# A change to a kernel

A Trainium2 kernel in raw Bass. Each change is traced through the code before it is run; then its result is given, and at the end why.

## The inputs

The reference program's inputs, by name, type and shape:

~~~text
x: float32 [4096, 256]
src: int32 [65536]
dst: int32 [65536]
edge_attr_16: float32 [65536, 16]
edge_weight: float32 [65536]
L0_gnn_vn_emb0: float32 [256]
L0_gnn_We: float32 [5, 16, 256]
L0_gnn_be: float32 [5, 256]
L0_gnn_W1: float32 [5, 256, 512]
L0_gnn_b1: float32 [5, 512]
L0_gnn_W2: float32 [5, 512, 256]
L0_gnn_b2: float32 [5, 256]
L0_gnn_bn_g: float32 [5, 256]
L0_gnn_bn_b: float32 [5, 256]
L0_gnn_bn_m: float32 [5, 256]
L0_gnn_bn_v: float32 [5, 256]
L0_gnn_Wv1: float32 [4, 256, 256]
L0_gnn_bv1: float32 [4, 256]
L0_gnn_vn_g: float32 [4, 256]
L0_gnn_vn_b: float32 [4, 256]
L0_gnn_vn_m: float32 [4, 256]
L0_gnn_vn_v: float32 [4, 256]
L0_gnn_Wv2: float32 [4, 256, 256]
L0_gnn_bv2: float32 [4, 256]
L1_gnn_W_rel: float32 [256, 256]
L1_gnn_b_rel: float32 [256]
L1_gnn_W_root: float32 [256, 256]
L1_gnn_gamma: float32 [256]
L1_gnn_beta: float32 [256]
L2_gnn_W: float32 [256, 256]
L2_gnn_att_src: float32 [8, 32]
L2_gnn_att_dst: float32 [8, 32]
L2_gnn_bias: float32 [256]
L3_gnn_W1: float32 [256, 256]
L3_gnn_b1: float32 [256]
L3_gnn_W2: float32 [256, 256]
L3_gnn_b2: float32 [256]
L3_gnn_W3: float32 [256, 256]
L3_gnn_b3: float32 [256]
~~~

## The kernel

This version passes the check below. Parts that the changes do not touch are left out, as marked.

~~~python
import numpy as np
import concourse.bass as bass
from concourse import mybir
from contextlib import ExitStack
F32 = mybir.dt.float32
I32 = mybir.dt.int32
ALU = mybir.AluOpType
ACT = mybir.ActivationFunctionType
AX = mybir.AxisListType
P = 128
N = 4096
D = 256
# ... lines 13 to 16 left out
HEADS = 8
# ... lines 18 to 28 left out
GW = D + HEADS
AW = D + HEADS + 1
RW = AW + 3
# ... lines 32 to 35 left out
def build(nc, x, src, dst, edge_attr, edge_weight, vn_emb0, We, be, W1, b1, W2, b2, bn_g, bn_b, bn_m, bn_v,
# ... lines 37 to 39 left out
    with ctx:
# ... lines 41 to 51 left out
        H = sb("H", [P, NB * D])
        AGG = sb("AGG", [P, NB * AW])
        Y = sb("Y", [P, NB * D])
# ... lines 55 to 58 left out
        S = sb("S", [P, U, P])
# ... lines 60 to 87 left out
        tab = sb("tab", [P, 2, GW])
# ... lines 89 to 93 left out
        stats = sb("stats", [P, NB, 6])
# ... lines 95 to 154 left out
        f_tab, f_stored = sem("f_tab"), sem("f_stored")
# ... lines 156 to 196 left out
        def copied(o, i):
            return nc.vector.tensor_scalar(o, i, 1.0, None, ALU.mult)
# ... lines 199 to 247 left out
        def weighted_pass(k, loads, first_pe, first_dve):
            def block_of(t, b, pitch=D):
                return t[:, bass.ds(b * pitch, D)]
            def a_block(b):
                return nc.s_assert_within(b, 0, NB - 1, skip_runtime_bounds_check_because="a block of the octet")
            with nc.Block() as block:
# ... lines 254 to 260 left out
                def _(pe):
# ... lines 262 to 311 left out
                    for b in range(NB):
# ... lines 313 to 316 left out
                        nc.tensor.matmul(psV[:, 0:D], ones[:, :], Y[:, D * b:D * b + D],
                                         start=(b == 0), stop=(b == NB - 1))
                @block.scalar
                def _(act):
                    act.reg_mov(nw_act, 1)
                    def root(m, b):
                        act.wait_ge(w_turned, m)
                        nc.scalar.copy(tin[:, 1, :], block_of(H, b)).then_inc(w_rooted, 1)
# ... lines 325 to 347 left out
                def _(dve):
                    nc.vector.memset(AGG[:, :], 0.0)
# ... lines 350 to 357 left out
                    def add_sums():
                        a = block_of(AGG, last(), AW)
                        return nc.vector.tensor_tensor(a, a, psA[:, 0:D], ALU.add)
                    def put_in(m, b):
                        dve.wait_ge(w_turned, m)
                        copied(tin[:, 0, :], block_of(AGG, b, AW)).then_inc(w_in, 1)
                    def finish(m, b):
                        dve.wait_ge(w_result, m)
                        nc.vector.tensor_tensor(block_of(Y, b), psO[:, 0:D], bias_row[:, :], ALU.add
# ... lines 367 to 403 left out
        def message_pass(l, loads, loads_behind, first_work, w2, own_loads, next_be):
            Hc, Hn = (H, Y) if l % 2 == 0 else (Y, H)
            tmp = shared[:, 8 * D:9 * D]
            def block_of(t, b, pitch=D):
                return t[:, bass.ds(b * pitch, D)]
            def a_block(b):
                return nc.s_assert_within(b, 0, NB - 1, skip_runtime_bounds_check_because="a block of the octet")
            with nc.Block() as block:
# ... lines 412 to 510 left out
                def _(act):
                    nc.scalar.copy(whole(AGG, D, AW), whole(Hc)).then_inc(sums_start, 1)
# ... lines 513 to 527 left out
                    def move(n, b1, b2):
                        act.wait_ge(f_tab, n)
                        if next_be is not None:
                            act.dma_start(tables[(l + 1) % 2][bass.ds(b2 * P, P), :], tab[:, 0, 0:D]
                                          ).then_inc(f_stored, 16)
                        else:
                            act.dma_start(tab[:, 0, 0:D], x[bass.ds(b1 * P, P), :]).then_inc(f_stored, 16)
                    def norm_step(b):
                        if next_be is None:
                            k = act.snap(nn_act)
                            act.wait_ge(n_tab, k)
                            act.dma_start(tables[(l + 1) % 2][bass.ds(b * P, P), :], tab[:, 1, 0:D]
# ... lines 540 to 576 left out
                    else:
# ... lines 578 to 581 left out
                        act.dma_start(tables[(l + 1) % 2][(NB - 1) * P:NB * P, :], tab[:, 1, 0:D]
# ... lines 583 to 590 left out
                def _(dve):
# ... lines 592 to 601 left out
                    def add_sums():
                        a = block_of(AGG, last(), AW)
# ... lines 604 to 607 left out
                    def put_in(n, b):
                        dve.wait_ge(f_turned, n)
                        copied(tin[:, 0, :], block_of(AGG, b, AW)).then_inc(f_in, 1)
                    def normalise(b):
                        k = dve.snap(nn_dve)
                        hn = block_of(Hn, b)
# ... lines 614 to 616 left out
                        nc.vector.tensor_scalar(hn, hn, mv[:, 0, 0:1], rstd[:, 0:1], ALU.subtract, ALU.mult)
                        dve.drain()
                        dve.wait_ge(n_stored, k * 16)
                        copied(tab[:, 1, 0:D], hn).then_inc(n_tab, 1)
                        dve.drain()
                        dve.reg_add(nn_dve, nn_dve, 1)
                    def finish(n, b, before):
                        hn = block_of(Hn, b)
                        if next_be is None:
                            normalise(before)
                        if next_be is not None:
                            nc.vector.scalar_tensor_tensor(hn, tmp, 0.0, block_of(Hc, b), ALU.max, ALU.add)
                            dve.drain()
                            dve.wait_ge(f_stored, n * 16)
                            nc.vector.tensor_tensor(tab[:, 0, 0:D], hn, next_be[:, :], ALU.add).then_inc(f_tab, 1)
                            nc.vector.tensor_tensor(hn, hn, vn[:, :], ALU.add)
                        else:
                            nc.vector.tensor_tensor(hn, tmp, block_of(Hc, b), ALU.add)
                            dve.drain()
                            dve.wait_ge(f_stored, n * 16)
                            nc.vector.tensor_tensor(hn, hn, tab[:, 0, 0:D], ALU.add).then_inc(f_tab, 1)
                            dve.drain()
                            nc.vector.bn_stats(stats[:, 0, :], hn)
                            dve.drain()
                            nc.vector.bn_aggr(mv[:, 0, :], stats[:, 0, :]).then_inc(n_in, 1)
# ... lines 642 to 701 left out
        def conv_pass(n, k, bias, w, loads=None):
            final = n == 2
            def block_of(t, b, pitch=D):
                return t[:, bass.ds(b * pitch, D)]
            def a_block(b):
                return nc.s_assert_within(b, 0, NB - 1, skip_runtime_bounds_check_because="a block of the octet")
            with nc.Block() as block:
# ... lines 709 to 742 left out
                                    if u % 4 == 0:
                                        pe.wait_ge(onehot_ready, c + u + 4)
                                    ins = nc.tensor.matmul(psA[:, 0:D], S[:, u, :], ring[:, q, 0:D],
                                                           start=(u == 0), stop=(u == U - 1))
                                    if u == 0 and first:
                                        ins.then_inc(octet_free, 1)
                                    if u % 4 == 3:
                                        ins.then_inc(onehot_used, 4)
                                pe.reg_add(npe, npe, U)
                            unit(True)
                            with pe.If(cnt > 1):
                                with pe.Fori(1, cnt):
                                    m = pe.snap(nf_pe)
                                    unit(False)
                                    if not final:
                                        turn(m)
                                        result(m)
                                    pe.reg_add(nf_pe, nf_pe, 1)
                    if not final:
                        m = pe.snap(nf_pe)
                        turn(m)
                        result(m)
                        pe.drain()
                        pe.sem_inc(f_turned, 1)
                        pe.sem_inc(f_result, 1)
                    pe.reg_add(nf_pe, nf_pe, 2)
                @block.scalar
                def _(act):
                    nc.scalar.copy(whole(AGG, D, AW), whole(Y)).then_inc(sums_start, 1)
                    act.reg_mov(done_act[0], 0)
                    act.reg_mov(done_act[1], 0)
                    def copy(m):
                        if final:
                            act.wait_ge(f_in, m)
                            nc.scalar.activation(rstd[:, 0:1], mv[:, 0, 1:2],
                                                 ACT.Sqrt, bias=eps[:, 0:1]).then_inc(f_copied, 1)
                        else:
                            act.wait_ge(f_turned, m + 1)
                            nc.scalar.activation(tT[:, 0, :], psT[:, 0:D], ACT.Relu).then_inc(f_copied, 1)
                    def move(m, b):
                        act.wait_ge(f_tab, m)
                        act.dma_start((out if final else tables[(n + 1) % 2])[bass.ds(b * P, P), :], tab[:, 0, 0:D]
                                      ).then_inc(f_stored, 16)
                    with act.Fori(0, NG) as i:
                        for ob in range(OB):
                            lo, cnt = span_of(act, OB * i + ob)
                            next_indices(act, k, i, ob)
                            with act.If(cnt > 1):
                                with act.Fori(1, cnt) as j:
                                    m = act.snap(nf_act)
                                    copy(m)
                                    move(m, a_block(act.snap(done_act[0])))
                                    act.reg_mov(done_act[0], a_block(lo + j - 1))
                                    act.reg_add(nf_act, nf_act, 1)
                    m = act.snap(nf_act)
                    copy(m)
                    move(m, a_block(act.snap(done_act[0])))
                    if not final:
                        act.drain()
                        act.sem_inc(f_copied, 1)
                    move(m + 1, NB - 1)
                    act.reg_add(nf_act, nf_act, 2)
                    act.wait_ge(f_stored, act.snap(nf_act) * 16)
                    act.sem_inc(loads_seen, 1)
                @block.vector
                def _(dve):
                    nc.vector.memset(psA[:, 0:D], 0.0)
                    dve.reg_mov(last_blk, 0)
                    dve.reg_mov(done_dve[0], 0)
                    if final:
                        nc.vector.tensor_tensor(whole(H), whole(H), over(bias), ALU.add)
                    dve.drain()
                    dve.wait_ge(sums_start, L + n + 1)
                    def last():
                        return a_block(dve.snap(last_blk))
                    def dinv_of(b):
                        return dinv[:, bass.ds(b, 1)]
                    def add_sums():
                        a = block_of(AGG, last(), AW)
                        return nc.vector.tensor_tensor(a, a, psA[:, 0:D], ALU.add)
# ... lines 823 to 831 stand in the diff
                            dve.wait_ge(f_turned, m)
                            nc.vector.scalar_tensor_tensor(tin[:, 0, :], a, dinv_of(b), bias, ALU.mult, ALU.add
                                                           ).then_inc(f_in, 1)
                    def finish(m, b):
                        if final:
                            dve.wait_ge(f_copied, m)
# ... lines 838 to 844 stand in the diff
                            dve.wait_ge(f_result, m)
                            nc.vector.tensor_scalar(block_of(Y, b), psO[:, 0:D], dinv_of(b), None, ALU.mult
                                                    ).then_inc(f_used, 1)
                            dve.drain()
                            dve.wait_ge(f_stored, m * 16)
                            copied(tab[:, 0, 0:D], block_of(Y, b)).then_inc(f_tab, 1)
                    with dve.Fori(0, NG) as i:
                        for ob in range(OB):
                            h = OB * i + ob
                            lo, cnt = span_of(dve, h)
                            def unit(blk):
                                c = dve.snap(nd)
                                one_hots(dve, h, blk, c, 0)
                                dve.wait_ge(onehot_used, c + U)
                                dve.wait_ge(unit_added, c + U)
                                add_sums().then_inc(unit_added, U)
                                one_hots(dve, h, blk, c, 1)
                                dve.reg_add(nd, nd, U)
                            unit(lo)
                            dve.reg_mov(last_blk, lo)
                            with dve.If(cnt > 1):
                                with dve.Fori(1, cnt) as j:
                                    m = dve.snap(nf_dve)
                                    b = a_block(lo + j)
                                    unit(b)
                                    dve.drain()
                                    finish(m, a_block(dve.snap(done_dve[0])))
                                    put_in(m, last())
                                    dve.reg_mov(done_dve[0], last_blk)
                                    dve.reg_mov(last_blk, b)
                                    dve.reg_add(nf_dve, nf_dve, 1)
                                    dve.drain()
                    c = dve.snap(nd)
                    m = dve.snap(nf_dve)
                    dve.wait_ge(onehot_used, c + U)
                    dve.wait_ge(unit_added, c + U)
                    add_sums()
                    dve.drain()
                    finish(m, a_block(dve.snap(done_dve[0])))
                    dve.drain()
                    put_in(m, last())
                    finish(m + 1, last())
                    dve.drain()
                    if not final:
                        dve.sem_inc(f_in, 1)
                    dve.reg_add(nf_dve, nf_dve, 2)
        def attention_pass(k, loads):
            W = 3 * 2 * HEADS
            W2 = 2 * HEADS
            PW = 3 * HEADS + 1
            found = small[:, 0:U * W2].rearrange("p (u h) -> p u h", u=U)
            zeros = stk_f[:, 3 * U * P // 2:2 * U * P].bitcast(BF16)[:, 0:U * W]
            turnedS = [psE[:, 512 * g:512 * g + 256].bitcast(BF16) for g in range(2)]
            sT, dT = psE[:, 1024:1024 + P], psE[:, 1024 + P:1024 + 2 * P]
            runT, lastT = psE[:, 1536:1536 + P], psE[:, 1536 + P:1536 + 2 * P]
            GT, DT = GTp[:, P:2 * P], DTp[:, P:2 * P]
            AR = 2 * U
            hot_sets = [flat(t[:, :, :]).bitcast(BF16).rearrange("p (u e) -> p u e", u=U) for t in (tin, tT, tT2)]
            offsets = [small2[:, U * n:U * n + U] for n in range(3)]
            picks_b = scale_row[:, 0:MT * PW // 2].bitcast(BF16).rearrange("p (t w) -> p t w", w=PW)
            rest_f = flat(picks[:, :, :])[:, 0:P].rearrange("p (t h) -> p t h", h=HEADS)
            FLAG = 2.0 ** 126
            shift_now, shift_new, decay = vn[:, :], be_in[:, :], be_row[:, :]
            am, ad = flat(a_max[:, :, :]), flat(a_dst[:, :, :])
            def heads(t):
                return t.rearrange("p (b h) -> p b h", h=HEADS)
            def high(ap):
                halves = ap.bitcast(BF16).rearrange("p (e two) -> p e two", two=2)
                return halves[:, :, 1:2].rearrange("p e o -> p (e o)")
            def sums_bank(eng, c):
                start = nc.s_assert_within((c & U) * (512 // U), 0, 512,
                                           skip_runtime_bounds_check_because="0 or 512")
                return psAT[:, bass.ds(eng.snap(start), AW)]
            def in_range(b):
                return nc.s_assert_within(b, 0, NB - 1, skip_runtime_bounds_check_because="a block of the octet")
            def step_on(i, n):
                if isinstance(i, int):
                    return i + n
                return nc.s_assert_within(i + n, 0, NG - 1, skip_runtime_bounds_check_because="below NG") if n else i
            def ahead(i, ob, by, work):
# ... lines 925 to 936 left out
            with nc.Block() as block:
# ... lines 938 to 981 left out
                def _(pe):
# ... lines 983 to 1049 left out
                    def step(i, ob, picking):
                        h = OB * i + ob
                        n = 2 * (i + 1) + ob
                        def sums(c, first, u0, u1):
                            bank = sums_bank(pe, c)
                            for u in range(u0, u1):
# ... lines 1056 to 1060 left out
                                ins = nc.tensor.matmul(bank, S_att[ob if first else OB][:, u, :],
                                                       ring[:, AR + U * (ob % 2) + u, 0:AW],
# ... lines 1063 to 1193 left out
                def _(dve):
# ... lines 1195 to 1198 left out
                    nc.vector.tensor_copy(a_max[:, :, :], whole(AGG, HEADS, AW, D))
                    nc.vector.memset(psT[:, 0:AW], 0.0)
# ... lines 1201 to 1213 left out
                    def scan(n):
# ... lines 1215 to 1218 left out
                        with dve.If(uns > 0):
# ... lines 1220 to 1222 left out
                            with dve.Fori(1, P) as s:
                                nc.vector.tensor_tensor(pen[:, :], DT, DTp[:, bass.ds(P - s, P)], ALU.is_equal)
                                dve.drain()
                                nc.vector.tensor_scalar(pen[:, :], pen[:, :], 1.0, BIG, ALU.subtract, ALU.mult)
# ... lines 1227 to 1233 left out
                                nc.vector.tensor_tensor(last[:, :], last[:, :], pen[:, :], ALU.mult)
                                dve.drain()
                        with dve.Else():
# ... lines 1237 to 1239 left out
                            nc.vector.tensor_scalar(pen[:, :], pen[:, :], -BIG, None, ALU.mult)
# ... lines 1241 to 1243 left out
                        nc.vector.tensor_tensor(run[:, :], run[:, :], last[:, :], ALU.mult).then_inc(runs_ready, 1)
                        number(n + 1)
                    def split_picks(n):
# ... lines 1247 to 1250 left out
                        nc.vector.tensor_scalar(picks_b[:, :, PW - 1:PW],
                                                lastT.rearrange("p (t h) -> p t h", h=HEADS)[:, :, 0:1],
                                                FLAG, None, ALU.mult)
# ... lines 1254 to 1290 left out
                    def new_shift():
                        nc.vector.tensor_tensor(shift_new, am, ad, ALU.add)
                        dve.drain()
                        nc.vector.scalar_tensor_tensor(shift_new, shift_new, 0.2, shift_new, ALU.mult, ALU.max)
# ... lines 1295 to 1300 left out
                    def rescale(i):
# ... lines 1302 to 1306 left out
                        def unit(b, first):
                            f = decay[:, bass.ds(b * HEADS, HEADS)]
                            a = AGG[:, bass.ds(b * AW, D)].rearrange("p (h c) -> p h c", h=HEADS)
                            nc.vector.tensor_tensor(a, a, f.unsqueeze(2).to_broadcast([P, HEADS, C]), ALU.mult)
                            a = AGG[:, bass.ds(b * AW + D, HEADS)]
                            nc.vector.tensor_tensor(a, a, f, ALU.mult)
                        units(dve, lo, count, unit)
                        dve.drain()
                    def add_sums():
# ... lines 1316 to 1318 left out
                        a = AGG[:, bass.ds(in_range(dve.snap(last_blk)) * AW, AW)]
# ... lines 1320 to 1338 left out
                    def exponents(i, ob):
# ... lines 1340 to 1347 left out
                        nc.vector.scalar_tensor_tensor(al[:, :, :], al[:, :, :], 0.2, al[:, :, :],
                                                       ALU.mult, ALU.max)
# ... lines 1350 to 1352 left out
                    def step(i, ob, picking):
# ... lines 1354 to 1356 left out
                        for g in range(2):
                            r = row_slots(ob)[:, 4 * g:4 * g + 4, :]
                            hv = r[:, :, 0:D].rearrange("p u (h c) -> p u h c", h=HEADS)
                            nc.vector.tensor_tensor(
                                hv, hv, r[:, :, D:GW].unsqueeze(3).to_broadcast([P, 4, HEADS, C]),
                                ALU.mult).then_inc(weighed, 4)
# ... lines 1363 to 1397 left out
                    nc.vector.memset(whole(AGG, HEADS, AW, D), 1.0)
                    nc.vector.memset(whole(AGG, 1, AW, GW), 0.0)
                    nc.vector.tensor_tensor(shift_now, am, ad, ALU.add)
                    dve.drain()
                    nc.vector.scalar_tensor_tensor(shift_now, shift_now, 0.2, shift_now, ALU.mult, ALU.max)
# ... lines 1403 to 1547 left out
        with nc.Block() as block:
            @block.sync
            def _(sp):
# ... lines 1551 to 1554 left out
                sp.dma_start(AGG[:, 0:NO * P].rearrange("p (h v) -> p h v", v=P),
# ... lines 1556 to 1588 left out
            def _(act):
# ... lines 1590 to 1592 left out
                for c in range(4):
                    act.dma_start(whole(H)[:, 8 * c:8 * c + 8, :],
                                  x.rearrange("(b p) f -> p b f", p=P)[:, 8 * c:8 * c + 8, :]).then_inc(x_in[c], 16)
            @block.vector
            def _(dve):
# ... lines 1598 to 1606 left out
                nc.vector.memset(ring[:, :, AW - 1:RW], 1.0)
# ... lines 1608 to 1643 left out
        on_vector([
# ... lines 1645 to 1654 left out
            lambda: nc.vector.tensor_scalar(mixed, last_of, -1.0, NB - 1.0, ALU.mult, ALU.add),
            lambda: nc.vector.scalar_tensor_tensor(last_of, mixed, flag, last_of, ALU.mult, ALU.add),
            lambda: nc.vector.scalar_tensor_tensor(mixed, first_of, flag, first_of, ALU.mult, ALU.subtract),
            lambda: nc.vector.tensor_tensor(last_of, last_of, mixed, ALU.add),
            lambda: nc.vector.tensor_scalar_add(last_of, last_of, 1.0),
            lambda: nc.vector.scalar_tensor_tensor(mixed, last_of, float(NB), mixed, ALU.mult, ALU.subtract),
# ... lines 1661 to 1730 left out
        with nc.Block() as block:
# ... lines 1732 to 1737 left out
            def _(dve):
# ... lines 1739 to 1743 left out
                for c in range(4):
                    dve.wait_ge(x_in[c], 16)
                    nc.vector.tensor_tensor(blocks(Y, c), blocks(H, c), over(be_row[:, :], 8), ALU.add
                                            ).then_inc(table_made, 1)
                dve.wait_ge(features_in, 16)
                for hp in range(NO // 2):
                    if hp % 8 == 4:
                        nc.vector.tensor_tensor(blocks(H, hp // 8), blocks(H, hp // 8), over(vn[:, :], 8), ALU.add)
                    ea = AGG[:, 2 * P * hp:2 * P * hp + 2 * P]
# ... lines 1753 to 1800 left out
            def _(sp):
# ... lines 1802 to 1805 left out
                for c in range(4):
                    sp.wait_ge(table_made, c + 1)
                    sp.dma_start(node_view[:, 8 * c:8 * c + 8, :], whole(Y)[:, 8 * c:8 * c + 8, :]
# ... lines 1809 to 1820 left out
        def layer(l, last_layer):
# ... lines 1822 to 1831 left out
            def first_pe(pe):
                if not last_layer:
                    now = H if l % 2 == 0 else Y
# ... lines 1835 to 1859 left out
            def first_dve(dve):
# ... lines 1861 to 1866 left out
                chain(lambda: nc.vector.tensor_copy(ab, we_rep[:, :]),
# ... lines 1868 to 1870 left out
                      lambda: nc.vector.tensor_scalar(a, ab, wpart[:, 0:1], None, ALU.mult),
                      lambda: nc.vector.scalar_tensor_tensor(a, bb, wpart[:, 1:2], a, ALU.mult, ALU.add))
                nc.vector.scalar_tensor_tensor(we_stk[:, :], c, wpart[:, 2:3], a, ALU.mult, ALU.add
                                               ).then_inc(we_split, 1)
                dve.wait_ge(roots, l + 1)
                chain(lambda: nc.vector.reciprocal(rows[:, 0, :], rows[:, 0, :]),
                      lambda: nc.vector.tensor_tensor(scale_row[:, :], rows[:, 0, :], rows[:, 1, :], ALU.mult),
                      lambda: nc.vector.tensor_tensor(bias_row[:, :], rows[:, 4, :], rows[:, 2, :], ALU.subtract),
                      lambda: nc.vector.tensor_tensor(bias_row[:, :], bias_row[:, :], scale_row[:, :], ALU.mult),
                      lambda: nc.vector.tensor_tensor(bias_row[:, :], bias_row[:, :], rows[:, 3, :], ALU.add),
                      lambda: nc.vector.tensor_tensor(w2[:, :, :], w2[:, :, :], over(scale_row[:, :], 4), ALU.mult))
                if last_layer:
                    return
                chain(lambda: nc.vector.reciprocal(vrows[:, 0, :], vrows[:, 0, :]),
                      lambda: nc.vector.tensor_tensor(scale_row[:, :], vrows[:, 0, :], vrows[:, 1, :], ALU.mult),
                      lambda: nc.vector.tensor_tensor(vrows[:, 2, :], vrows[:, 4, :], vrows[:, 2, :], ALU.subtract),
                      lambda: nc.vector.tensor_tensor(vrows[:, 2, :], vrows[:, 2, :], scale_row[:, :], ALU.mult),
# ... lines 1888 to 1891 left out
                nc.vector.tensor_scalar(vtT, psT[:, 0:D], 1.0, None, ALU.mult).then_inc(vn_dve, 1)
                dve.wait_ge(vn_pe, VPE * l + 3)
                chain(lambda: nc.vector.tensor_tensor(vtin, psO[:, 0:D], scale_row[:, :], ALU.mult),
# ... lines 1895 to 1897 left out
                nc.vector.tensor_scalar(vtT, psT[:, 0:D], 1.0, None, ALU.mult).then_inc(vn_dve, 1)
# ... lines 1899 to 1906 left out
        def block_stats(b, t, pitch):
            return nc.vector.bn_stats(stats[:, b, :], blk(t, b, D, pitch))
# ... lines 1909 to 1917 left out
        def layer_norm(store=None, t=AGG, pitch=AW):
# ... lines 1919 to 1921 left out
            with nc.Block() as block:
                @block.vector
                def _(dve):
                    for b in range(NB):
                        ins = nc.vector.bn_aggr(mv[:, b, :], stats[:, b, :])
# ... lines 1927 to 1930 left out
                    nc.vector.scalar_tensor_tensor(shift[:, :], mv[:, :, 0:1].rearrange("p b o -> p (b o)"), -1.0,
                                                   rstd[:, :], ALU.mult, ALU.mult)
                    dve.drain().then_inc(norm_ready, 1)
                    for b in range(0, NB, 2):
                        nc.vector.tensor_scalar(H[:, D * b:D * b + D], t[:, pitch * b:pitch * b + D],
                                                mv[:, b, 0:1], rstd[:, b:b + 1], ALU.subtract, ALU.mult
                                                ).then_inc(norm_done, 1)
                @block.scalar
                def _(act):
# ... lines 1940 to 1943 left out
                    for b in range(1, NB, 2):
                        nc.scalar.activation(H[:, D * b:D * b + D], t[:, pitch * b:pitch * b + D], ACT.Identity,
# ... lines 1946 to 1948 left out
                def _(sp):
                    if store:
                        for c in range(4):
# ... lines 1952 to 1954 left out
                            sp.dma_start(store[:, b:b + NB // 4, :], whole(H)[:, b:b + NB // 4, :]
# ... lines 1956 to 1982 left out
        H, Y = Y, H
# ... lines 1984 to 2021 left out
        def sums(b0, b1):
            return rows_of(AGG, b0, b1, AW)
        on_vector([lambda: nc.vector.tensor_scalar(scale_row[:, :], psV[:, 0:D], 1.0 / N, None, ALU.mult)])
# ... lines 2025 to 2027 left out
        with nc.Block() as block:
            @block.vector
            def _(dve):
                for g in dve_groups:
                    r = rows_of(Y, GRP * g, GRP * g + GRP)
                    nc.vector.tensor_tensor(r, r, over(scale_row[:, :], GRP), ALU.subtract).then_inc(squares_dve, 1)
                prod = tin2[:, :, :]
                for r, scores in ((0, D), (1, D + HEADS)):
                    nc.vector.tensor_tensor(prod, hT[:, :, 0:D], att_rows[:, r:r + 1, :].to_broadcast([P, 2, D]),
                                            ALU.mult)
# ... lines 2038 to 2043 left out
            def _(pool):
                for g in pool_groups:
                    r = rows_of(Y, GRP * g, GRP * g + GRP)
                    nc.gpsimd.tensor_tensor(r, r, over(scale_row[:, :], GRP), ALU.subtract).then_inc(squares_pool, 1)
            @block.scalar
            def _(act):
                for g in range(NB // GRP):
# ... lines 2051 to 2054 left out
                    nc.scalar.activation(rows_of(AGG, GRP * g, GRP * g + GRP), rows_of(Y, GRP * g, GRP * g + GRP), ACT.Square
                                         ).then_inc(squared, 1)
            @block.tensor
            def _(pe):
                for b in range(NB):
                    if b % GRP == 0:
                        pe.wait_ge(squared, b // GRP + 1)
                    nc.tensor.matmul(psV[:, 0:D], ones[:, :], AGG[:, D * b:D * b + D],
# ... lines 2063 to 2065 left out
        on_vector([lambda: nc.vector.reciprocal(scale_row[:, :], scale_row[:, :]),
                   lambda: nc.vector.tensor_tensor(scale_row[:, :], scale_row[:, :], rows[:, 0, :], ALU.mult)])
        def own(b0, b1):
            return rows_of(Y, b0, b1)
        def add_h(e, b0, b1):
            return e.tensor_tensor(sums(b0, b1), sums(b0, b1), rows_of(H, b0, b1), ALU.add)
        def relu_add(e, b0, b1):
            if e is nc.vector:
                return e.scalar_tensor_tensor(own(b0, b1), own(b0, b1), 0.0, rows_of(H, b0, b1), ALU.max, ALU.add)
            e.tensor_scalar(own(b0, b1), own(b0, b1), 0.0, None, ALU.max)
            e.drain()
            return e.tensor_tensor(own(b0, b1), own(b0, b1), rows_of(H, b0, b1), ALU.add)
        on_both(lambda e, b0, b1: e.tensor_tensor(own(b0, b1), own(b0, b1), over(scale_row[:, :], b1 - b0),
                                                  ALU.mult),
                lambda e, b0, b1: e.tensor_tensor(own(b0, b1), own(b0, b1), over(rows[:, 1, :], b1 - b0), ALU.add),
                relu_add, relu_add, stats_of=(Y, D))
        layer_norm(t=Y, pitch=D)
        def pre_h(dve, b, q):
            return copied(tin[:, q, :], blk(H, b))
        def post_att(dve, b, q):
            r = result_of(q, GW + HEADS)
            nc.vector.tensor_copy(blk(flat(a_dst[:, :, :]), b, HEADS, HEADS), r[:, GW:GW + HEADS])
            return copied(blk(AGG, b, GW, AW), r[:, 0:GW])
        def store_att(sp, b, q):
            t = att_table[bass.ds(b * P, P), :] if not isinstance(b, int) else att_table[b * P:b * P + P, :]
            return sp.dma_start(t, blk(AGG, b, GW, AW))
# ... lines 2092 to 2096 left out
        den, count = whole(AGG, HEADS, AW, D), whole(AGG, 1, AW, GW)
# ... lines 2098 to 2102 left out
        def weigh_rows(e, b0, b1):
            r = sums(b0, b1).rearrange("p b (h c) -> p b h c", h=HEADS)
            return e.tensor_tensor(r, r, inverse[:, b0:b1, :].unsqueeze(3).to_broadcast([P, b1 - b0, HEADS, C]),
                                   ALU.mult)
        on_both(weigh_rows,
                lambda e, b0, b1: e.tensor_tensor(sums(b0, b1), sums(b0, b1), over(rows[:, 2, :], b1 - b0), ALU.add),
                add_h, stats_of=(AGG, AW))
# ... lines 2110 to 2114 left out
        def post_conv(dve, b, q):
            return nc.vector.tensor_scalar(blk(Y, b), result_of(q), dv(b), None, ALU.mult)
        def table_conv(pool, b, q):
            return nc.gpsimd.tensor_copy(tab[:, q, 0:D], blk(Y, b))
        def store_conv(sp, b, q):
            return sp.dma_start(node_rows(b), tab[:, q, 0:D])
# ... lines 2121 to 2144 left out
~~~

## The check

Each version is built for the chip and then run in the instruction-level simulator with its race detector on. The run must end, and the outputs must be finite and agree with the reference within bounds. A version can fail by a data race, a semaphore race, a deadlock, NaN or inf, wrong values, a read of memory that it has not written, or a refusal by the build. The simulator fills memory that was never written with NaN and refuses most reads of bytes that still belong to an earlier tile.

## Change 1, to the kernel above

~~~diff
--- before.py
+++ after.py
@@ -823,9 +823,10 @@
                     def put_in(m, b):
                         a = block_of(AGG, b, AW)
                         if final:
-                            nc.vector.scalar_tensor_tensor(a, a, dinv_of(b), block_of(H, b), ALU.mult, ALU.add)
+                            y = block_of(Y, b)
+                            nc.vector.scalar_tensor_tensor(y, a, dinv_of(b), block_of(H, b), ALU.mult, ALU.add)
                             dve.drain()
-                            nc.vector.bn_stats(stats[:, 0, :], a)
+                            nc.vector.bn_stats(stats[:, 0, :], y)
                             dve.drain()
                             nc.vector.bn_aggr(mv[:, 0, :], stats[:, 0, :]).then_inc(f_in, 1)
                         else:
@@ -838,7 +839,7 @@
                             nc.vector.reciprocal(rstd[:, 0:1], rstd[:, 0:1])
                             dve.drain()
                             dve.wait_ge(f_stored, m * 16)
-                            nc.vector.tensor_scalar(tab[:, 0, 0:D], block_of(AGG, b, AW),
+                            nc.vector.tensor_scalar(tab[:, 0, 0:D], block_of(Y, b),
                                                     mv[:, 0, 0:1], rstd[:, 0:1],
                                                     ALU.subtract, ALU.mult).then_inc(f_tab, 1)
                         else:
~~~

### Trace

1. The diff, hunk by hunk.
   - Hunk 1, `put_in`, `final` branch: the `scalar_tensor_tensor` output moves from `a = block_of(AGG, b, AW)` in place to `y = block_of(Y, b)`. `bn_stats` reads `y`.
   - Hunk 2, `finish`, `final` branch: the normalising `tensor_scalar` reads `block_of(Y, b)` instead of `block_of(AGG, b, AW)`.
   - No semaphore, PSUM bank or allocation changes. The non-final branches are untouched.

2. Shapes and legality. `Y = sb("Y", [P, NB * D])`; `block_of(t, b, pitch=D)` gives columns 256b to 256b+255. The last block ends at 256·NB, the end of the tensor. AGG had pitch AW = 256+8+1 = 265, so the default pitch is the right one for Y. The swap `H, Y = Y, H` exchanges two tensors of one shape. The new instruction reads AGG and H in SBUF and writes SBUF, with `dinv_of(b)` as a [P, 1] scalar. All start at partition 0, so the skill's rule on inputs in different quadrants is not touched. The non-final `finish` already writes a VectorE result to `block_of(Y, b)` with a run-time block.

3. Does anything still read Y when `put_in` overwrites a block? ScalarE opens the pass with `nc.scalar.copy(whole(AGG, D, AW), whole(Y)).then_inc(sums_start, 1)`. VectorE runs `dve.wait_ge(sums_start, L + n + 1)`. With n = 2 the target is L+3: L message passes and three convolutions make L+3 increments, so the last is this very copy. The increment rides on the reading instruction, hence the read is over before any write to Y. The printed ScalarE lines afterwards touch `mv`, `rstd`, `tab` and `out`, not Y. The PE, sync and GpSimd bodies are partly left out; the printed matmul reads `S` and `ring`. The gather source is a DRAM table filled from `tab`. No printed reader remains.

4. First loop trip. Suppose lo = 0: `last_blk` = 0, `done_dve[0]` = 0. `unit(b)` with b = 1 runs `add_sums` on AGG block 0, then `dve.drain()`. `finish(m, 0)` now reads Y block 0. Was it written? The earlier `whole(Y)` copy read it as convolution 1's output, so it holds finite data from the preceding pass. The result is a placeholder for `out` block 0, as `done_act[0]` also starts at 0.

5. On that trip `put_in(m, 0)` follows without a drain and writes Y block 0 while `finish` may still be reading it. Is that a new write-after-read? Both are VectorE instructions. The skill describes the next op as not starting until the pipe empties, and warns only that written data may not yet be visible; the hazard here is the reverse, a read followed by a write. ACT/DVE queues are strict FIFO, so the earlier instruction takes its input first. The old form had the same pair on AGG block 0. On other trips the blocks differ.

6. A middle trip, j = 5 with lo = 0: `done_dve[0]` = 3, `last_blk` = 4. `finish(m, 3)` reads Y block 3, written by `put_in` at j = 4; that trip ended with `dve.drain()`. `put_in(m, 4)` reads AGG block 4, whose `add_sums` precedes the `dve.drain()` before `finish`. It writes Y block 4; drain; `bn_stats` reads it; drain; `bn_aggr` increments `f_in`. `done_dve[0]` becomes 4, so the next `finish` names the block just written.

7. The tail. `add_sums(); dve.drain(); finish(m, done); dve.drain(); put_in(m, last()); finish(m + 1, last())`. The last call reads Y block `last`, written before the two drains inside `put_in`. `dve.wait_ge(f_copied, m)` still guards `rstd`, and `dve.wait_ge(f_stored, m * 16)` still guards `tab`. Read-after-write is closed by the drains.

8. Values. Is the placeholder in `out` block 0 replaced? `move` stores block 0 again when its true `finish` arrives; the second `f_tab` follows the wait on the first `f_stored`, so the stores are ordered. For true blocks, Y holds dinv·AGG + (H + bias), exactly what AGG held. Could a block be updated after `put_in`? `add_sums` changes only AGG at `last_blk`, and Y needs no later sum because `put_in` runs once the block is left. A later reader of AGG's old contents would lie in lines 2121 to 2144, left out; `out` is already stored in this pass.

9. Weighing. The riskiest new access is the write to `block_of(Y, b)` against ScalarE's `whole(Y)` read; `dve.wait_ge(sums_start, L + n + 1)` closes it. The read in the first `finish` closes because Y was filled earlier, and later ones close by `dve.drain()`. No printed line leads to a fault, so the forecast is a pass.

Verdict before the run: it passes the check (chance of passing: 93 in 100).

### Result

The version failed with a data race.

~~~text
RaceCondition: Single-core race (core 0)
WRITE(H) without proper synchronization with prior op READ(H) which is DVE instruction #8737, but this WRITE is only synchronized with DVE instructions through #8736.
Prior Instruction I-28290 : DVE TensorScalarPtr out=[dt.float32@tab_set:[[528, 128], [1, 256]]] in=[dt.float32@H_set:R[DVE_tmp_28295][[8192, 128], [1, 256]], dt.float32@mv_set:[[64, 128], [1, 1]], dt.float32@rstd_set:[[32, 128], [1, 1]]] op0=AluOpType.subtract reverse0=False op1=AluOpType.mult reverse1=False apply_transpose=False is_tensor_scalar_addr=False is_scalar_tensor_tensor=False is_tensor_tensor_scan=False negate_second_output=False  update:S[f_tab]++1
Current Instruction I-28305 : DVE TensorScalarPtr out=[dt.float32@H_set:R[DVE_tmp_28303][[8192, 128], [1, 256]]] in=[dt.float32@AGG_set:R[DVE_tmp_28310][[8480, 128], [1, 256]], dt.float32@dinv_set:R[DVE_tmp_28314][[32, 128], [1, 1]], dt.float32@Y_set:R[DVE_tmp_28316][[8192, 128], [1, 256]]] op0=AluOpType.mult reverse0=False op1=AluOpType.add reverse1=False apply_transpose=False is_tensor_scalar_addr=False is_scalar_tensor_tensor=True is_tensor_tensor_scan=False negate_second_output=False 
~~~

## Trying a fix

The message pairs I-28290, the tensor_scalar of the final finish that reads a block and adds to f_tab, with I-28305, the scalar_tensor_tensor of put_in. DVE #8737 is the prior read; the write is ordered only behind DVE through #8736. After H, Y = Y, H, H_set is the tensor that the code calls Y. On the first loop trip done_dve[0] is 0, and with lo = 0 last() is 0 too, so finish(m, 0) reads Y block 0 and put_in(m, 0) overwrites it with no drain between. Step 5 saw this pair and wrongly cleared it by queue order. The new output y set it off. A repair must complete the read before the write. The tail already has a drain between these calls; the loop needs the same one, since the other printed Y accesses are already separated.

~~~diff
--- before.py
+++ after.py
@@ -871,4 +871,5 @@
                                     dve.drain()
                                     finish(m, a_block(dve.snap(done_dve[0])))
+                                    dve.drain()
                                     put_in(m, last())
                                     dve.reg_mov(done_dve[0], last_blk)
~~~

The drain completes the read of Y in finish before put_in issues its write, as in the tail. It adds no semaphore count and waits only for VectorE work whose own waits are unchanged, so it brings no cycle. Later reads of Y follow the drains in put_in and at the trip's end. What remains is a reader of Y or of AGG's old contents in a left-out line, which the first error could have hidden; that is a small risk. Chance of passing: 93 in 100.

The patched version passed the check.

The run confirms that a `dve.drain()` between `finish` and `put_in` removes the reported race and that no second fault lay behind it; the patched version was not run on a chip. It cures the race that the check reports and keeps the whole change. The loop is shared, so the drain also runs when `final` is false and on trips whose blocks differ, where this pair does not need it. Inside the `final` branch of `put_in`, before the write, it would spare the non-final passes.

## Why change 1 failed

The rule of the check comes from the message: on one engine, issue order alone did not count as ordering this write after the earlier read. A drain before the write supplies that order. The message gives run-time registers in place of block numbers, and `span_of` is left out, so it is inferred that the two blocks meet on the first trip, with `lo` = 0.

The old code had the same undrained pair on AGG. What spared it is not printed; likely it was the in-place form, whose instruction also reads the block it writes.

On a chip this should do no harm. If the blocks coincide, the value read is a placeholder, and block 0 of `out` is stored again, ordered by the `f_stored` and `f_tab` waits; otherwise the blocks are disjoint. This is not run on a chip.

The trace in hindsight. Step 5 went wrong. It asked "Is that a new write-after-read?", then closed the pair with "ACT/DVE queues are strict FIFO, so the earlier instruction takes its input first". Queue order was assumed to satisfy the race detector. It also leaned on the next op "not starting until the pipe empties", while the same page of the Trainium skill adds that a next op that is not held starts earlier.

"The old form had the same pair" was no closure: the old write was in place on AGG, and the new one writes a tensor that the instruction does not read.

The printed tail would have raised the doubt, since its drain is missing from the loop; the patched version adds it there and passes. Step 3's "No printed reader remains" was false too: it went through the other engines and left out VectorE's own `finish`. Step 9 then ranked the `whole(Y)` read as the riskiest access, when the loop pair was. Step 8's finding that the placeholder is replaced in order holds, but does not bear on the reported race.

To carry over. When a VectorE result moves from an in-place update to another tensor, look for an earlier read, on the same engine, of the bytes that it now writes, with no drain or wait before the new write, and do not close it by queue order alone. Compare the loop with the drains of its tail.
